# A change to a kernel

A Trainium2 kernel in Tile. Each change is traced through the code before it is run; then its result is given, and at the end why.

## The inputs

The reference program's inputs, by name, type and shape:

~~~text
L0_attn_hidden_states: float32 [16, 512, 256]
L0_attn_W_in: float32 [256, 1024]
L0_attn_conv_w: float32 [4, 512]
L0_attn_conv_b: float32 [512]
L0_attn_W_x: float32 [512, 48]
L0_attn_W_dt: float32 [16, 512]
L0_attn_b_dt: float32 [512]
L0_attn_A_log: float32 [512, 16]
L0_attn_D: float32 [512]
L0_attn_W_out: float32 [512, 256]
L0_ffn_w_gate: float32 [704, 256]
L0_ffn_w_up: float32 [704, 256]
L0_ffn_w_down: float32 [256, 704]
L1_attn_Wq: float32 [256, 256]
L1_attn_bq: float32 [256]
L1_attn_Wk: float32 [256, 256]
L1_attn_bk: float32 [256]
L1_attn_Wv: float32 [256, 256]
L1_attn_bv: float32 [256]
L1_attn_Wo: float32 [256, 256]
L1_attn_bo: float32 [256]
L1_ffn_base_w: float32 [256, 256]
L1_ffn_base_b: float32 [256]
L1_ffn_lora_A: float32 [256, 8]
L1_ffn_lora_B: float32 [8, 8, 256]
L1_ffn_router_w: float32 [8, 256]
L1_ffn_router_b: float32 [8]
~~~

## The kernel

This version passes the check below. Parts that the changes do not touch are left out, as marked.

~~~python
from contextlib import ExitStack
import concourse.bass as bass
import concourse.tile as tile
from concourse import mybir
from concourse._compat import with_exitstack
from concourse.masks import make_identity
F32 = mybir.dt.float32
BF16 = mybir.dt.bfloat16
AF = mybir.ActivationFunctionType
ALU = mybir.AluOpType
AX = mybir.AxisListType
PSUM = bass.MemoryType.PSUM
P = 128
NB, SEQ, D = 16, 512, 256
NC4 = SEQ // P
KD = D // P
DFF = 704
KF = 6
BLK = 16
DI = 512
NDC = DI // P
NS = 16
DTR = 16
DCONV = 4
NH, HD = 16, 16
NE, NR = 8, 8
NX = NE * NR + 1
EPS = 1e-5
MASKED = -1e30
# ... lines 30 to 61 left out
):
    nc = tc.nc
    const = ctx.enter_context(tc.tile_pool(name="const", bufs=1))
    ident = const.tile([P, P], F32, name="ident")
    make_identity(nc, ident)
    ones = const.tile([1, P], F32, name="ones")
    nc.gpsimd.memset(ones, 1.0)
    eps = const.tile([P, 1], F32, name="eps")
    nc.gpsimd.memset(eps, EPS)
    xs = []
    for b in range(NB):
        xb = const.tile([P, NC4, D], F32, name=f"x{b}", tag=f"x{b}")
        xs.append(xb)
    def load_x(b):
        nc.sync.dma_start(out=xs[b], in_=hidden[b].rearrange("(c p) d -> p c d", p=P))
    def store_x(b):
        nc.sync.dma_start(out=out[b].rearrange("(c p) d -> p c d", p=P), in_=xs[b])
    def layernorm(b):
        x = xs[b]
        st = lnp.tile([P, NC4, 6], F32, name="st", tag="st")
        mv = lnp.tile([P, NC4, 2], F32, name="mv", tag="mv")
# ... lines 83 to 85 left out
        sd = lnp.tile([P, NC4], F32, name="sd", tag="sd")
        nc.scalar.activation(sd, mv[:, :, 1], AF.Sqrt, bias=eps)
        rs = lnp.tile([P, NC4], F32, name="rs", tag="rs")
        nc.vector.reciprocal(rs, sd)
        xh = lnp.tile([P, NC4, D], F32, name="xh", tag="xw")
        for c in range(NC4):
            nc.vector.tensor_scalar(
                xh[:, c, :], x[:, c, :], mv[:, c, 0:1], rs[:, c : c + 1],
                op0=ALU.subtract, op1=ALU.mult,
            )
        return xh
    def transpose_seq(xh, dst, psum_pool, tag, order=lambda ins: ins):
        for k in range(KD):
            pt = psum_pool.tile([P, SEQ], F32, name="pt", tag=tag)
            for c in range(NC4):
                order(nc.tensor.transpose(
                    pt[:, c * P : (c + 1) * P], xh[:, c, k * P : (k + 1) * P], ident
                ))
            nc.scalar.copy(dst[:, k, :], pt)
    BIG = float(2 ** 22)
    def quantise(pool, src, dst, n):
# ... lines 107 to 109 left out
        ns = pool.tile([P, nb], F32, name="ns", tag="q_ns")
# ... lines 111 to 114 left out
        ri = pool.tile([P, nb], F32, name="ri", tag="q_ri")
        nc.vector.reciprocal(ri, ns)
        nc.vector.tensor_scalar(ri, ri, 2.0 ** -24 - 1.0, None, op0=ALU.mult)
        v = pool.tile([P, n], F32, name="v", tag="q_v")
        v3 = v.rearrange("p (n k) -> p n k", k=BLK)
        nc.vector.tensor_tensor(
            v3, s3, ri.unsqueeze(2).to_broadcast([P, nb, BLK]), op=ALU.mult
        )
        c = pool.tile([P, n], F32, name="c", tag="q_c")
        nc.scalar.activation(c, v, AF.Abs, scale=BIG)
        yield
        nc.vector.scalar_tensor_tensor(v, c, 1.5 * BIG, v, op0=ALU.max, op1=ALU.add)
        nc.vector.scalar_tensor_tensor(v, c, 1.5 * BIG, v, op0=ALU.max, op1=ALU.subtract)
        nc.vector.tensor_tensor(
            d3, v3, ns.unsqueeze(2).to_broadcast([P, nb, BLK]), op=ALU.mult
        )
    def ffn_weights(wpool):
        wgT = wpool.tile([P, KD, DFF], F32, name="wgT")
        wuT = wpool.tile([P, KD, DFF], F32, name="wuT")
        wdT = wpool.tile([P, KF, D], F32, name="wdT")
        nc.vector.memset(wdT[64:, KF - 1, :], 0.0)
        with tc.tile_pool(name="wq", bufs=1) as wq, tc.tile_pool(
            name="wq_ps", bufs=2, space=PSUM
        ) as wps:
            nfull = DFF // P
            rest = DFF - nfull * P
            for src, dst in ((w_gate, wgT), (w_up, wuT)):
                raw = wq.tile([P, KF, D], F32, name="raw", tag="raw", bufs=2)
# ... lines 143 to 148 left out
                q = wq.tile([P, KF, D], F32, name="q", tag="q", bufs=2)
# ... lines 150 to 154 left out
                for k in range(KD):
                    for c0, c1 in ((0, 4), (4, KF)):
                        pt = wps.tile([P, 4, P], F32, name="pt", tag="pt")
# ... lines 158 to 166 left out
            raw = wq.tile([P, KD, DFF], F32, name="rawd", tag="raw", bufs=2)
            nc.sync.dma_start(out=raw, in_=w_down.rearrange("(c p) k -> p c k", p=P))
            q = wq.tile([P, KD, DFF], F32, name="qd", tag="q", bufs=2)
# ... lines 170 to 174 left out
            for f in range(KF):
                fw = min(P, DFF - f * P)
                pt = wps.tile([P, 4, P], F32, name="pt", tag="pt")
# ... lines 178 to 185 left out
    def ffn_phase(weights, first):
        wgT, wuT, wdT = weights
        HF = DFF // 2
        with tc.tile_pool(name="f", bufs=2) as fp, tc.tile_pool(
            name="f_ps", bufs=2, space=PSUM
        ) as ps:
            xTs, hs, hqs = {}, {}, {}
            def make_x(b):
                xh = layernorm(b)
                xq = fp.tile([P, NC4, D], F32, name="xq", tag="xq")
                yield from quantise(
                    fp, xh.rearrange("p c d -> p (c d)"),
                    xq.rearrange("p c d -> p (c d)"), NC4 * D,
                )
                yield
                xT = fp.tile([P, KD, SEQ], F32, name="xT", tag="xT")
                transpose_seq(xq, xT, ps, "tr")
                xTs[b] = xT
            def make_h(b, pair, j):
                xT, h = xTs[b], hs[b, pair]
                c = pair * 2 + j
                for half in range(2):
                    cols = slice(half * HF, (half + 1) * HF)
                    g = ps.tile([P, HF], F32, name="g", tag="g")
                    u = ps.tile([P, HF], F32, name="u", tag="u")
# ... lines 211 to 216 left out
                    sl = fp.tile([P, HF], F32, name="sl", tag="sl", bufs=3)
                    nc.scalar.activation(sl, g, AF.Silu)
                    nc.vector.tensor_tensor(h[:, j, cols], sl, u, op=ALU.mult)
            def quantise_h(b, pair):
                h = hs.pop((b, pair))
                hq = fp.tile([P, 2, DFF], F32, name="hq", tag="hq")
                hqs[b, pair] = hq
                yield from quantise(
                    fp, h.rearrange("p c f -> p (c f)"),
                    hq.rearrange("p c f -> p (c f)"), 2 * DFF,
                )
            def make_o(b, pair, j):
                hq = hqs[b, pair]
                c = pair * 2 + j
                hT = fp.tile([P, KF, P], F32, name="hT", tag="hT")
                for f0, f1 in ((0, 4), (4, KF)):
                    pt = ps.tile([P, 4, P], F32, name="pt", tag="tr")
# ... lines 234 to 243 left out
                o = ps.tile([P, D], F32, name="o", tag="o")
# ... lines 245 to 254 left out
            if first:
                for b in range(min(3, NB)):
                    load_x(b)
            for _ in make_x(0):
                pass
            units = [(b, pair) for b in range(NB) for pair in range(2)]
            ahead = iter(())
            for n in range(len(units) + 2):
                H = units[n] if n < len(units) else None
                Q = units[n - 1] if 0 <= n - 1 < len(units) else None
                O = units[n - 2] if n >= 2 else None
                if H and H[1] == 0:
                    if first and H[0] + 3 < NB:
                        load_x(H[0] + 3)
                    ahead = make_x(H[0] + 1) if H[0] + 1 < NB else iter(())
                quant = quantise_h(*Q) if Q else iter(())
                if H:
                    hs[H] = fp.tile([P, 2, DFF], F32, name="h", tag="h")
                    make_h(*H, 0)
                next(quant, None)
                if O:
                    make_o(*O, 0)
                next(ahead, None)
                if H:
                    make_h(*H, 1)
                next(quant, None)
                if O:
                    make_o(*O, 1)
                    del hqs[O]
                next(ahead, None)
    def mamba_phase():
        with tc.tile_pool(name="mw", bufs=1) as mw, tc.tile_pool(
            name="m1", bufs=1
        ) as m1, tc.tile_pool(name="m2", bufs=2) as m2, tc.tile_pool(
            name="m_y", bufs=1, space=PSUM
        ) as ps_y, tc.tile_pool(name="m_da", bufs=4, space=PSUM) as ps_da, tc.tile_pool(
            name="m_ps", bufs=2, space=PSUM
        ) as ps, tc.tile_pool(name="m_d", bufs=2, space=bass.MemoryType.DRAM) as md:
            def act(out, in_, func, **kw):
                return tc.keep_in_program_order(nc.scalar.activation(out, in_, func, **kw))
            w_in = mw.tile([P, KD, 2 * DI], F32, name="w_in")
            nc.sync.dma_start(out=w_in, in_=W_in.rearrange("(k p) f -> p k f", p=P))
            w_x = mw.tile([P, NDC, P], F32, name="w_x")
# ... lines 298 to 304 left out
            w_dt = mw.tile([P, DI], F32, name="w_dt")
            nc.vector.memset(w_dt, 0.0)
            nc.sync.dma_start(out=w_dt[:DTR, :], in_=W_dt)
            w_out = mw.tile([P, NDC, D], F32, name="w_out")
            nc.sync.dma_start(out=w_out, in_=W_out.rearrange("(c p) f -> p c f", p=P))
            cw = mw.tile([P, NDC, DCONV], F32, name="cw")
            nc.sync.dma_start(out=cw, in_=conv_wT.rearrange("(c p) k -> p c k", p=P))
            a_neg = mw.tile([P, NDC, NS], F32, name="a_neg")
            nc.sync.dma_start(out=a_neg, in_=A_log.rearrange("(c p) n -> p c n", p=P))
            act(a_neg, a_neg, AF.Exp)
            nc.vector.tensor_scalar(a_neg, a_neg, -1.0, None, op0=ALU.mult)
            vecs = {}
            for name, src in (("cb", conv_b), ("bdt", b_dt), ("dsk", D_skip)):
                t = mw.tile([P, NDC], F32, name=name)
                nc.sync.dma_start(out=t, in_=src.rearrange("(c p) -> p c", p=P))
                vecs[name] = t
            dskd = mw.tile([P, NDC, P], F32, name="dskd")
            cwd = mw.tile([P, NDC, DCONV, P], F32, name="cwd")
            for c in range(NDC):
                nc.vector.tensor_scalar(
                    dskd[:, c, :], ident, vecs["dsk"][:, c : c + 1], None, op0=ALU.mult
                )
                for k in range(DCONV):
                    nc.vector.tensor_scalar(
                        cwd[:, c, k, :], ident, cw[:, c, k : k + 1], None, op0=ALU.mult
                    )
            xps = []
            for i in range(2):
                xp = mw.tile([P, SEQ + DCONV - 1], F32, name=f"xp{i}")
                nc.gpsimd.memset(xp[:, : DCONV - 1], 0.0)
                xps.append(xp)
            state, xTs, zss, rows, norms, bds, xhs = {}, {}, {}, {}, {}, {}, {}
            def mm():
                return ps.tile([P, SEQ], F32, name="p", tag="mm")
            def in_proj(xT, f):
                p = mm()
                for k in range(KD):
                    nc.tensor.matmul(
                        p, lhsT=w_in[:, k, f * P : (f + 1) * P], rhs=xT[:, k, :],
                        start=(k == 0), stop=(k == KD - 1),
                    )
                return p
            def fetch(t):
                b, n = t // (2 * NS), t % NS
                if b < NB:
                    bc = m2.tile([P, 2, SEQ], F32, name="bc", tag="bc", bufs=4)
                    nc.sync.dma_start(
                        out=bc, in_=bds[b][n : n + 1].to_broadcast([P, 2, SEQ])
                    )
                    rows[t] = bc
            def stats(b):
                x = xs[b]
                st = m1.tile([P, NC4, 6], F32, name="st", tag="st")
                mv = m1.tile([P, NC4, 2], F32, name="mv", tag="mv", bufs=2)
                norms[b] = mv
                for c in range(NC4):
                    nc.vector.bn_stats(out=st[:, c, :], in_=x[:, c, :])
                    nc.vector.bn_aggr(out=mv[:, c, :], in_=st[:, c, :])
                    yield
            def log_var(b):
                r = m1.tile([P, NC4], F32, name="r", tag="r", bufs=2)
                act(r, norms[b][:, :, 1], AF.Ln, bias=eps)
                norms[b] = (norms[b], r)
            def norm_scale(b):
                mv, r = norms[b]
                act(r, r, AF.Exp, scale=-0.5)
                v = m1.tile([P, NC4], F32, name="v", tag="v")
                g = m1.tile([P, NC4], F32, name="g", tag="g")
                nm = m1.tile([P, NC4], F32, name="nm", tag="nm", bufs=2)
                nc.gpsimd.tensor_scalar(v, mv[:, :, 1], EPS, None, op0=ALU.add)
                nc.gpsimd.tensor_tensor(g, r, r, op=ALU.mult)
                nc.gpsimd.tensor_tensor(g, g, v, op=ALU.mult)
                nc.gpsimd.tensor_scalar(g, g, -0.5, 1.5, op0=ALU.mult, op1=ALU.add)
                nc.gpsimd.tensor_tensor(r, r, g, op=ALU.mult)
                nc.gpsimd.tensor_tensor(nm, mv[:, :, 0], r, op=ALU.mult)
                nc.gpsimd.tensor_scalar(nm, nm, -1.0, None, op0=ALU.mult)
                norms[b] = (r, nm)
            def normalise(b, c0):
                if c0 == 0:
                    xhs[b] = m1.tile([P, NC4, D], F32, name="xh", tag="xw")
                r, nm = norms[b]
                for c in (c0, c0 + 1):
                    act(
                        xhs[b][:, c, :], xs[b][:, c, :], AF.Identity,
                        bias=nm[:, c : c + 1], scale=r[:, c : c + 1],
                    )
            def prepare(b):
                xh = xhs.pop(b)
                xT = m1.tile([P, KD, SEQ], F32, name="xT", tag="xT")
                def turn(k):
                    p = mm()
                    for c in range(NC4):
                        nc.tensor.transpose(
                            p[:, c * P : (c + 1) * P], xh[:, c, k * P : (k + 1) * P], ident
                        )
                    return p
                p0 = turn(0)
                yield
                act(xT[:, 0, :], p0, AF.Copy)
                p1 = turn(1)
                yield
                act(xT[:, 1, :], p1, AF.Copy)
                if b:
                    act(zss[b - 1], zss[b - 1], AF.Silu)
                yield
                us = [
                    m2.tile([P, 2, SEQ], F32, name="u", tag="u", bufs=3) for _ in range(2)
                ]
                def taps(c, half, p):
                    for k in (2 * half, 2 * half + 1):
                        nc.tensor.matmul(
                            p, lhsT=cwd[:, c, k, :], rhs=xps[c % 2][:, k : k + SEQ],
                            start=(k == 0), stop=(k == DCONV - 1),
                        )
                def to_xp(c, p):
                    act(xps[c % 2][:, DCONV - 1 :], p, AF.Copy)
                def to_u(c, p):
                    act(
                        us[c // 2][:, c % 2, :], p, AF.Identity,
                        bias=vecs["cb"][:, c : c + 1],
                    )
                p0 = in_proj(xT, 0)
                yield
                to_xp(0, p0)
                p1 = in_proj(xT, 1)
                yield
                to_xp(1, p1)
                for c in range(NDC):
                    q = mm()
                    taps(c, 0, q)
                    yield
                    taps(c, 1, q)
                    yield
                    to_u(c, q)
                    if c < 2:
                        p = in_proj(xT, c + 2)
                        yield
                        to_xp(c + 2, p)
                for h in range(2):
                    act(us[h], us[h], AF.Silu)
                o = b >= 2 and out_half(b - 2, 0)
                for _ in range(2):
                    next(o, None) if o else None
                    yield
                if o:
                    next(o, None)
                p = mm()
                for c in range(NDC):
                    nc.tensor.matmul(
                        p, lhsT=w_x[:, c, :], rhs=us[c // 2][:, c % 2, :],
                        start=(c == 0), stop=(c == NDC - 1),
                    )
                    if c == 1:
                        yield
                yield
                proj = m1.tile([P, SEQ], F32, name="proj", tag="proj")
                act(proj, p, AF.Copy)
                bd = md.tile([NS, 2, SEQ], F32, name="bd", tag="bd")
                for i in range(2):
# ... lines 464 to 468 left out
                for h in range(2):
                    dts.append(m2.tile([P, 2, SEQ], F32, name="dt", tag="dt", bufs=3))
                    es.append(m2.tile([P, 2, SEQ], F32, name="dtu", tag="dtu", bufs=3))
                def low(c):
                    p = mm()
                    nc.tensor.matmul(
                        p, lhsT=w_dt[:, c * P : (c + 1) * P], rhs=proj,
                        start=True, stop=True,
                    )
                    return p
                def split(c, p):
                    bdt = vecs["bdt"][:, c : c + 1]
                    act(dts[c // 2][:, c % 2, :], p, AF.Relu, bias=bdt)
                    act(es[c // 2][:, c % 2, :], p, AF.Abs, bias=bdt)
                p = low(0)
                yield
                split(0, p)
                p, q = low(1), low(2)
                yield
                split(1, p)
                split(2, q)
                p = low(3)
                yield
                split(3, p)
                for h in range(2):
                    act(es[h], es[h], AF.Exp, scale=-1.0)
                o = b >= 2 and out_half(b - 2, 1)
                if o:
                    next(o)
                yield
                if o:
                    next(o, None)
                p = in_proj(xT, NDC)
                lgs = []
                for h in range(2):
                    lg = m2.tile([P, 2, SEQ], F32, name="lg", tag="lg")
                    act(lg, es[h], AF.Ln, bias=1.0)
                    lgs.append(lg)
                if b + 1 < NB:
                    log_var(b + 1)
                    norm_scale(b + 1)
                state[b] = (us, dts, es)
                t = tail(b, 0, lgs)
                next(t)
                yield
                if o:
                    next(o, None)
                zs = m2.tile([P, NDC, SEQ], F32, name="zs", tag="zs")
                zss[b] = zs
                for c in range(NDC):
                    act(zs[:, c, :], p, AF.Copy)
                    if c < NDC - 1:
                        p = in_proj(xT, NDC + c + 1)
                    next(t, None)
                    yield
                if b + 1 < NB:
                    normalise(b + 1, 0)
                next(t, None)
                yield
                if b + 1 < NB:
                    normalise(b + 1, 2)
                for _ in t:
                    pass
                tails[b] = tail(b, 1, lgs)
            def tail(b, h, lgs):
                us, dts, es = state[b]
                dt, e, lg, u = dts[h], es[h], lgs[h], us[h]
                w = m1.tile([P, 2, SEQ], F32, name="w", tag="xw")
                act(w, e, AF.Identity, bias=1.0)
                nc.vector.scalar_tensor_tensor(
                    lg, w, 1.0, lg, op0=ALU.is_gt, op1=ALU.mult
                )
                nc.vector.scalar_tensor_tensor(
                    w, w, 1.0, e, op0=ALU.subtract, op1=ALU.subtract
                )
                yield
                for c in range(2):
                    nc.gpsimd.tensor_tensor(
                        lg[:, c, :], lg[:, c, :], w[:, c, :], op=ALU.subtract
                    )
                    yield
                    nc.gpsimd.tensor_tensor(
                        dt[:, c, :], dt[:, c, :], lg[:, c, :], op=ALU.add
                    )
                    yield
                    nc.gpsimd.tensor_tensor(e[:, c, :], dt[:, c, :], u[:, c, :], op=ALU.mult)
                    yield
            def finish_mult(b, half, y):
                cs = slice(2 * half, 2 * half + 2)
                zs = zss[b]
                nc.vector.tensor_tensor(zs[:, cs, :], zs[:, cs, :], y, op=ALU.mult)
            def out_half(b, half):
                zs = zss[b]
                o = ps.tile([P, 2, D], F32, name="o", tag="mm")
                for j in range(2):
                    t = 2 * half + j
                    for c in range(NDC):
                        nc.tensor.matmul(
                            o[:, j, :], lhsT=zs[:, c, t * P : (t + 1) * P],
                            rhs=w_out[:, c, :], start=(c == 0), stop=(c == NDC - 1),
                        )
                    yield
                xc = xs[b][:, 2 * half : 2 * half + 2, :]
                nc.vector.tensor_tensor(xc, xc, o, op=ALU.add)
                if half:
                    del zss[b]
            def close():
                for _ in range(2):
                    yield
                act(zss[NB - 1], zss[NB - 1], AF.Silu)
                for half in range(2):
                    for _ in range(8):
                        yield
                    for _ in out_half(NB - 2, half):
                        yield
            ys, tails = {}, {}
            def weigh(b, half, n, h, bc):
                if n == 0:
                    if ys:
                        (key, y), = ys.items()
                        finish_mult(*key, y)
                        ys.clear()
                    ys[b, half] = ps_y.tile([P, 2, SEQ], F32, name="y", tag="y")
                y = ys[b, half]
                nc.vector.tensor_tensor(
                    h, h, bc[:, 1:2, :].to_broadcast([P, 2, SEQ]), op=ALU.mult
                )
                for j in range(2):
                    if n == 0:
                        nc.tensor.matmul(
                            y[:, j, :], lhsT=dskd[:, 2 * half + j, :],
                            rhs=state[b][0][half][:, j, :], start=True, stop=False,
                        )
                    nc.tensor.matmul(
                        y[:, j, :], lhsT=ident, rhs=h[:, j, :],
                        start=False, stop=(n == NS - 1),
                    )
# ... lines 606 to 608 left out
            norm_scale(0)
            normalise(0, 0)
            normalise(0, 2)
            for _ in stats(1):
                pass
# ... lines 614 to 617 left out
            late = None
            for t in range(2 * NS * NB):
                b, half, n = t // (2 * NS), t // NS % 2, t % NS
                if n == 0 and half == 0:
                    ahead = prepare(b + 1) if b + 1 < NB else close()
                    stat = stats(b + 2) if b + 2 < NB else iter(())
                fetch(t + 2)
                bc = rows.pop(t)
                _, dts, dtus = state[b]
                bx = m2.tile([P, 2, SEQ], F32, name="bx", tag="bx")
                nc.gpsimd.tensor_tensor(
                    bx, dtus[half], bc[:, 0:1, :].to_broadcast([P, 2, SEQ]), op=ALU.mult
                )
                h = m2.tile([P, 2, SEQ], F32, name="h", tag="h", bufs=4)
                for j in range(2):
                    c = 2 * half + j
                    da = ps_da.tile([P, SEQ], F32, name="da", tag="da")
                    act(da, dts[half][:, j, :], AF.Exp, scale=a_neg[:, c, n : n + 1])
                    nc.vector.tensor_tensor_scan(
                        h[:, j, :], da, bx[:, j, :], 0.0, op0=ALU.mult, op1=ALU.add
                    )
                if half == 0 and n < 7:
                    next(tails[b], None)
                if half == 1 and n < NC4:
                    next(stat, None)
                next(ahead, None)
                if late:
                    weigh(*late)
                late = (b, half, n, h, bc)
                if half == 1 and n == NS - 1:
                    for _ in ahead:
                        pass
            weigh(*late)
            finish_mult(NB - 1, 1, ys.pop((NB - 1, 1)))
            for half in range(2):
                for _ in out_half(NB - 1, half):
                    pass
    def lora_weights(wpool):
        W = D + NE + NR
        wx = wpool.tile([P, KD, W], F32, name="lw_x")
# ... lines 658 to 667 left out
        lb = wpool.tile([NX, D], F32, name="lw_B")
# ... lines 669 to 673 left out
        br = wpool.tile([P, NE + NR], F32, name="lw_br")
        nc.vector.memset(br, 0.0)
        nc.sync.dma_start(out=br[:, :NE], in_=router_b.unsqueeze(0).to_broadcast([P, NE]))
        return wx, lb, br
    def lora_phase(weights, last):
        wx, lb, br = weights
        W = D + NE + NR
        with tc.tile_pool(name="l", bufs=2) as lp, tc.tile_pool(
            name="l_b", bufs=2, space=PSUM
        ) as ps_b, tc.tile_pool(name="l_ps", bufs=2, space=PSUM) as ps:
            xhs, xTs, copies = {}, {}, []
            cbs = []
            for i in range(3):
                cb = lp.tile([P, NC4, NX], F32, name=f"cb{i}", tag=f"cb{i}", bufs=1)
                nc.gpsimd.memset(cb[:, :, NE * NR :], 1.0)
                cbs.append(cb)
            def norm(b):
                x = xs[b]
                st = lp.tile([P, NC4, 6], F32, name="st", tag="st")
                mv = lp.tile([P, NC4, 2], F32, name="mv", tag="mv")
# ... lines 694 to 696 left out
                sd = lp.tile([P, NC4], F32, name="sd", tag="sd")
                nc.scalar.activation(sd, mv[:, :, 1], AF.Sqrt, bias=eps)
                rs = lp.tile([P, NC4], F32, name="rs", tag="rs")
                nc.vector.reciprocal(rs, sd)
                nm = lp.tile([P, NC4], F32, name="nm", tag="nm")
# ... lines 702 to 704 left out
                xh = lp.tile([P, NC4, D], F32, name="xh", tag="xw")
                for c in range(NC4):
                    nc.scalar.activation(
                        xh[:, c, :], x[:, c, :], AF.Identity,
                        bias=nm[:, c : c + 1], scale=rs[:, c : c + 1],
                    )
                xhs[b] = xh
            def turn(b):
                xT = lp.tile([P, KD, SEQ], F32, name="xT", tag="xT")
                transpose_seq(xhs.pop(b), xT, ps, "tr")
                xTs[b] = xT
            def base(b):
                xT = xTs.pop(b)
                s = lp.tile([P, NC4, NE + NR], F32, name="s", tag="s")
                for half in range(2):
                    o = ps_b.tile([P, 2, SEQ], F32, name="ob", tag="ob")
                    for j in range(2):
                        c = 2 * half + j
                        for k in range(KD):
                            nc.tensor.matmul(
                                o[:, j, :W], lhsT=xT[:, k, c * P : (c + 1) * P],
                                rhs=wx[:, k, :], start=(k == 0), stop=(k == KD - 1),
                            )
                    nc.vector.tensor_tensor(
                        s[:, 2 * half : 2 * half + 2, :], o[:, :, D:W],
                        br.unsqueeze(1).to_broadcast([P, 2, NE + NR]), op=ALU.add,
                    )
                    xc = xs[b][:, 2 * half : 2 * half + 2, :]
                    nc.vector.tensor_tensor(xc, xc, o[:, :, :D], op=ALU.add)
                lg, mid = s[:, :, :NE], s[:, :, NE:]
                mx = lp.tile([P, NC4], F32, name="mx", tag="mx")
                nc.vector.tensor_reduce(mx, lg, axis=AX.X, op=ALU.max)
                ex = lp.tile([P, NC4, NE], F32, name="ex", tag="ex")
                nc.vector.tensor_tensor(
                    ex, lg, mx.unsqueeze(2).to_broadcast([P, NC4, NE]), op=ALU.subtract
                )
                nc.scalar.activation(ex, ex, AF.Exp)
                nc.vector.tensor_reduce(mx, ex, axis=AX.X, op=ALU.add)
                nc.vector.reciprocal(mx, mx)
                gt = lp.tile([P, NC4, NE], BF16, name="gt", tag="gt")
                nc.vector.tensor_tensor(
                    gt, ex, mx.unsqueeze(2).to_broadcast([P, NC4, NE]), op=ALU.mult
                )
                cb = cbs[b % 3]
                nc.vector.tensor_tensor(
                    cb[:, :, : NE * NR].rearrange("p c (e r) -> p c e r", e=NE),
                    gt.unsqueeze(3).to_broadcast([P, NC4, NE, NR]),
                    mid.unsqueeze(2).to_broadcast([P, NC4, NE, NR]), op=ALU.mult,
                )
            def experts(b):
                cb = cbs[b % 3]
                pt = ps.tile([P, SEQ], F32, name="ct", tag="tr")
# ... lines 757 to 760 left out
                cT = lp.tile([NX, SEQ], F32, name="cT", tag="cT")
                copies.append(nc.scalar.copy(cT, pt[:NX, :]))
                for half in range(2):
                    o = ps.tile([P, 2, D], F32, name="o", tag="o")
# ... lines 765 to 784 left out
    def attn_phase(behind):
        RS, RM = HD, HD + 1
        NJ = NH // 4
        HV = HD + 1
        VW = NH * HV + 16
        EOFF = (0, 512, 1024, 896)
        EW = 1280
        PEAK = (((3, 0),), ((2, 0),), ((1, 0), (0, 2 * P)))
        WEIGH = ((0,), (1,), (2, 3))
        with tc.tile_pool(name="aw", bufs=1) as aw, tc.tile_pool(
            name="a", bufs=2
        ) as ap, tc.tile_pool(name="a_s", bufs=1, space=PSUM) as ps_s, tc.tile_pool(
            name="a_ps", bufs=2, space=PSUM
        ) as ps:
            wp = {}
            for name, w in (("q", Wq), ("k", Wk), ("v", Wv), ("o", Wo)):
                t = aw.tile([P, KD, D], F32, name=f"w{name}")
                nc.sync.dma_start(out=t, in_=w.rearrange("(k p) f -> p k f", p=P))
                wp[name] = t
            bvb = aw.tile([P, D], F32, name="bvb")
            nc.sync.dma_start(out=bvb, in_=bv.unsqueeze(0).to_broadcast([P, D]))
            bob = aw.tile([P, D], F32, name="bob")
            nc.sync.dma_start(out=bob, in_=bo.unsqueeze(0).to_broadcast([P, D]))
            bq_t = aw.tile([P, KD], F32, name="bq_t")
            nc.sync.dma_start(out=bq_t, in_=bq.rearrange("(k p) -> p k", p=P))
            nc.vector.tensor_scalar(bq_t, bq_t, 0.25, None, op0=ALU.mult)
            bk_t = aw.tile([P, KD], F32, name="bk_t")
            nc.sync.dma_start(out=bk_t, in_=bk.rearrange("(k p) -> p k", p=P))
            prow = aw.tile([P, 1], F32, name="prow")
# ... lines 814 to 820 left out
            is_s = aw.tile([P, 1], F32, name="is_s")
            nc.vector.tensor_scalar(is_s, prow, float(RS), None, op0=ALU.is_equal)
            neg_m = aw.tile([P, 1], F32, name="neg_m")
# ... lines 824 to 826 left out
            slope = aw.tile([P, NJ], F32, name="slope")
# ... lines 828 to 833 left out
            pos = aw.tile([P, SEQ], F32, name="pos")
# ... lines 835 to 839 left out
            for i in range(2):
                for j in range(NJ):
                    q = aw.tile([P, SEQ], F32, name=f"q{i}{j}")
# ... lines 843 to 846 left out
                    k = aw.tile([P, SEQ], F32, name=f"k{i}{j}")
# ... lines 848 to 852 left out
            def at(b, j):
                return (b % 2) * NJ + j
            id16 = aw.tile([P, P], BF16, name="id16")
            nc.vector.tensor_copy(id16, ident)
            mask = aw.tile([P, 2, P], BF16, name="mask")
# ... lines 858 to 863 left out
            mask_k = aw.tile([P, 2, P], BF16, name="mask_k")
# ... lines 865 to 871 left out
            for r in range(3):
                if r < 2:
                    mx = aw.tile([P, NC4, 4, 32], F32, name=f"mx{r}")
                    nc.gpsimd.memset(mx, 0.0)
                    mxs.append(mx)
                va = aw.tile([P, NC4, VW], F32, name=f"va{r}")
                nc.gpsimd.memset(va, 1.0)
                vas.append(va)
            def matmul(out, **kw):
                tc.keep_in_program_order(nc.tensor.matmul(out, **kw))
            def transpose(out, in_):
                tc.keep_in_program_order(nc.tensor.transpose(out, in_, ident))
            def project(b):
                x = xs[b]
                st = ap.tile([P, NC4, 6], F32, name="st", tag="st")
                mv = ap.tile([P, NC4, 2], F32, name="mv", tag="mv")
# ... lines 888 to 890 left out
                v = ap.tile([P, NC4], F32, name="v", tag="v")
                g = ap.tile([P, NC4], F32, name="g", tag="g")
                rs = ap.tile([P, NC4], F32, name="rs", tag="rs")
# ... lines 894 to 905 left out
                xh = ap.tile([P, NC4, D], F32, name="xh", tag="xh", bufs=1)
# ... lines 907 to 915 left out
                xT = ap.tile([P, KD, SEQ], F32, name="xT", tag="xT", bufs=1)
                for k in range(KD):
                    p = ps.tile([P, SEQ], F32, name="p", tag="mm")
# ... lines 919 to 924 left out
                for m in range(KD):
                    for name, ring in (("q", qs), ("k", ks)):
                        p = ps.tile([P, SEQ], F32, name="p", tag="mm")
# ... lines 928 to 934 left out
                        r = ap.tile([P, SEQ], F32, name=f"{name}u", tag=f"{name}u")
# ... lines 936 to 950 left out
                for half in range(2):
                    p = ps.tile([P, 2, D], F32, name="p", tag="mm")
# ... lines 953 to 999 left out
            def peak_rows(b, j):
                mx = mxs[(b * NJ + j) % 2]
                p = ps.tile([P, SEQ], F32, name="p", tag="mm")
                for t in range(NC4):
                    transpose(
                        p[:, t * P : (t + 1) * P],
                        mx[:, t, :, :].rearrange("p i e -> p (i e)"),
                    )
                q = ap.tile([P, SEQ], F32, name="qm", tag="qm", bufs=2)
                nc.vector.tensor_tensor(q, qs[at(b, j)], p, op=ALU.add)
                qms[b, j] = q
# ... lines 1011 to 1039 left out
            def apply(b, j, eT, o):
                va = vas[b % 3]
                for c in range(NC4):
                    for i in range(4):
                        h = 4 * j + i
                        matmul(
                            o[32 * i : 32 * i + 32, c * P :],
                            lhsT=va[:, c, h * HV : h * HV + 32],
                            rhs=eT[:, i, EOFF[c] : EOFF[c] + SEQ - c * P],
                            start=(c == 0), stop=(c == NC4 - 1),
                        )
            def divide(j, o, os):
                oT = ap.tile([P, SEQ], F32, name="oT", tag="oT")
                nc.scalar.copy(oT, o)
                yield 0, False
                p = ps.tile([P, NC4, 4, 32], F32, name="p", tag="mm")
# ... lines 1056 to 1060 left out
                ri = ap.tile([P, NC4, 4], F32, name="ri", tag="ri")
# ... lines 1062 to 1068 left out
            def close(b, os):
                oT = ap.tile([P, KD, SEQ], F32, name="oTk", tag="oTk", bufs=1)
                for k in range(KD):
                    p = ps.tile([P, SEQ], F32, name="p", tag="mm")
                    for t in range(NC4):
                        transpose(
                            p[:, t * P : (t + 1) * P], os[:, t, k * P : (k + 1) * P]
                        )
                    nc.scalar.copy(oT[:, k, :], p)
                    yield 2, False
                for half in range(2):
                    r = ps.tile([P, 2, D], F32, name="r", tag="mm")
                    for c in range(2):
                        t = 2 * half + c
                        for k in range(KD):
                            matmul(
                                r[:, c, :], lhsT=oT[:, k, t * P : (t + 1) * P],
                                rhs=wp["o"][:, k, :], start=(k == 0), stop=(k == KD - 1),
                            )
                        if c == 0:
                            yield 3, True
                    xc = xs[b][:, 2 * half : 2 * half + 2, :]
                    nc.vector.tensor_tensor(xc, xc, r, op=ALU.add)
                    yield 3, False
# ... lines 1093 to 1126 left out
            for u in range(len(units) + 2):
                A = units[u] if u < len(units) else None
                C = units[u - 1] if 0 <= u - 1 < len(units) else None
# ... lines 1130 to 1135 left out
                for n, (part, pair) in enumerate(steps):
                    W = C if n else Dn
                    wpart, wpair = steps[n - 1]
                    turns = []
                    if A:
                        sp = ps_s.tile([P, 2, SEQ], F32, name="s", tag="sp", bufs=2)
                        turns.append(peak_score(*A, part, pair, sp))
                    if W:
                        sw = ps_s.tile([P, 2, SEQ], F32, name="s", tag="sw")
# ... lines 1145 to 1151 left out
                    if n == 0:
                        if C:
                            peak_rows(*C)
                            eTs[C] = ap.tile([P, 4, EW], F32, name="eT", tag="eT")
                        if Dn:
                            if Dn[1] == 0:
                                oss[Dn[0]] = ap.tile([P, NC4, D], F32, name="os", tag="os")
                            o = ps.tile([P, SEQ], F32, name="o", tag="mm")
# ... lines 1160 to 1168 left out
    fd = ctx.enter_context(
        tc.tile_pool(name="fd", bufs=1, space=bass.MemoryType.DRAM)
    )
    kept = []
    with tc.tile_pool(name="fw", bufs=1) as fw, tc.tile_pool(name="ln", bufs=2) as lnp:
        weights = ffn_weights(fw)
        for i, w in enumerate(weights):
            d = fd.tile([P, w.shape[1], w.shape[2]], F32, name=f"wd{i}")
# ... lines 1177 to 1180 left out
    with tc.tile_pool(name="fw2", bufs=1) as fw, tc.tile_pool(
        name="ln2", bufs=2
    ) as lnp:
        weights = []
        for i, d in enumerate(kept):
            w = fw.tile([P, d.shape[1], d.shape[2]], F32, name=f"wk{i}")
# ... lines 1187 to 1189 left out
    lw = ctx.enter_context(tc.tile_pool(name="lw", bufs=1))
# ... lines 1191 to 1194 left out
_INS = [
# ... lines 1196 to 1223 left out
_TRANSPOSED = {"L0_attn_conv_w", "L1_ffn_base_w", "L1_ffn_router_w"}
_OUTS = [((NB, SEQ, D), "float32")]
def kernel(**inputs):
# ... lines 1227 to 1233 left out
    for name in _INS:
# ... lines 1235 to 1237 left out
        args.append(
            nc.dram_tensor(
# ... lines 1240 to 1242 left out
    for i, (shape, dtype) in enumerate(_OUTS):
        dt = _mybir.dt.from_np(_np.dtype(dtype))
        args.append(nc.dram_tensor(f"out_{i}_dram", shape, dt, kind="ExternalOutput").ap())
# ... lines 1246 to 1251 left out
~~~

## The check

Each version is built for the chip and then run in the instruction-level simulator with its race detector on. The run must end, and the outputs must be finite and agree with the reference within bounds. A version can fail by a data race, a semaphore race, a deadlock, NaN or inf, wrong values, a read of memory that it has not written, or a refusal by the build. The simulator fills memory that was never written with NaN and refuses most reads of bytes that still belong to an earlier tile. Tile gives a tile its slot at its first write; tiles of one tag take their slots in the order in which the code first writes them, while other ready work may be reordered; a deadlock over slots is found when the kernel is built.

## Change 1, to the kernel above

~~~diff
--- before.py
+++ after.py
@@ -87,7 +87,7 @@
         nc.scalar.activation(sd, mv[:, :, 1], AF.Sqrt, bias=eps)
         rs = lnp.tile([P, NC4], F32, name="rs", tag="rs")
         nc.vector.reciprocal(rs, sd)
-        xh = lnp.tile([P, NC4, D], F32, name="xh", tag="xw")
+        xh = lnp.tile([P, NC4, D], F32, name="xh", tag="xh")
         for c in range(NC4):
             nc.vector.tensor_scalar(
                 xh[:, c, :], x[:, c, :], mv[:, c, 0:1], rs[:, c : c + 1],
@@ -287,9 +287,9 @@
             name="m1", bufs=1
         ) as m1, tc.tile_pool(name="m2", bufs=2) as m2, tc.tile_pool(
             name="m_y", bufs=1, space=PSUM
-        ) as ps_y, tc.tile_pool(name="m_da", bufs=4, space=PSUM) as ps_da, tc.tile_pool(
-            name="m_ps", bufs=2, space=PSUM
-        ) as ps, tc.tile_pool(name="m_d", bufs=2, space=bass.MemoryType.DRAM) as md:
+        ) as ps_y, tc.tile_pool(name="m_h", bufs=1, space=PSUM) as ps_h, tc.tile_pool(
+            name="m_da", bufs=3, space=PSUM
+        ) as ps_da, tc.tile_pool(name="m_ps", bufs=1, space=PSUM) as ps, tc.tile_pool(name="m_d", bufs=2, space=bass.MemoryType.DRAM) as md:
             def act(out, in_, func, **kw):
                 return tc.keep_in_program_order(nc.scalar.activation(out, in_, func, **kw))
             w_in = mw.tile([P, KD, 2 * DI], F32, name="w_in")
@@ -483,13 +483,10 @@
                 p = low(0)
                 yield
                 split(0, p)
-                p, q = low(1), low(2)
-                yield
-                split(1, p)
-                split(2, q)
-                p = low(3)
-                yield
-                split(3, p)
+                for c in range(1, NDC):
+                    p = low(c)
+                    yield
+                    split(c, p)
                 for h in range(2):
                     act(es[h], es[h], AF.Exp, scale=-1.0)
                 o = b >= 2 and out_half(b - 2, 1)
@@ -533,18 +530,22 @@
             def tail(b, h, lgs):
                 us, dts, es = state[b]
                 dt, e, lg, u = dts[h], es[h], lgs[h], us[h]
-                w = m1.tile([P, 2, SEQ], F32, name="w", tag="xw")
-                act(w, e, AF.Identity, bias=1.0)
-                nc.vector.scalar_tensor_tensor(
-                    lg, w, 1.0, lg, op0=ALU.is_gt, op1=ALU.mult
-                )
-                nc.vector.scalar_tensor_tensor(
-                    w, w, 1.0, e, op0=ALU.subtract, op1=ALU.subtract
-                )
+                def rest(c):
+                    w = mm()
+                    act(w, e[:, c, :], AF.Identity, bias=1.0)
+                    nc.vector.scalar_tensor_tensor(
+                        lg[:, c, :], w, 1.0, lg[:, c, :], op0=ALU.is_gt, op1=ALU.mult
+                    )
+                    nc.vector.scalar_tensor_tensor(
+                        e[:, c, :], w, 1.0, e[:, c, :],
+                        op0=ALU.subtract, op1=ALU.subtract,
+                    )
+                rest(0)
                 yield
+                rest(1)
                 for c in range(2):
                     nc.gpsimd.tensor_tensor(
-                        lg[:, c, :], lg[:, c, :], w[:, c, :], op=ALU.subtract
+                        lg[:, c, :], lg[:, c, :], e[:, c, :], op=ALU.subtract
                     )
                     yield
                     nc.gpsimd.tensor_tensor(
@@ -590,8 +591,9 @@
                         ys.clear()
                     ys[b, half] = ps_y.tile([P, 2, SEQ], F32, name="y", tag="y")
                 y = ys[b, half]
+                g = m2.tile([P, 2, SEQ], F32, name="g", tag="g", bufs=4)
                 nc.vector.tensor_tensor(
-                    h, h, bc[:, 1:2, :].to_broadcast([P, 2, SEQ]), op=ALU.mult
+                    g, h, bc[:, 1:2, :].to_broadcast([P, 2, SEQ]), op=ALU.mult
                 )
                 for j in range(2):
                     if n == 0:
@@ -600,7 +602,7 @@
                             rhs=state[b][0][half][:, j, :], start=True, stop=False,
                         )
                     nc.tensor.matmul(
-                        y[:, j, :], lhsT=ident, rhs=h[:, j, :],
+                        y[:, j, :], lhsT=ident, rhs=g[:, j, :],
                         start=False, stop=(n == NS - 1),
                     )
             for _ in stats(0):
@@ -615,7 +617,6 @@
                 pass
             for t in range(2):
                 fetch(t)
-            late = None
             for t in range(2 * NS * NB):
                 b, half, n = t // (2 * NS), t // NS % 2, t % NS
                 if n == 0 and half == 0:
@@ -628,7 +629,7 @@
                 nc.gpsimd.tensor_tensor(
                     bx, dtus[half], bc[:, 0:1, :].to_broadcast([P, 2, SEQ]), op=ALU.mult
                 )
-                h = m2.tile([P, 2, SEQ], F32, name="h", tag="h", bufs=4)
+                h = ps_h.tile([P, 2, SEQ], F32, name="h", tag="h")
                 for j in range(2):
                     c = 2 * half + j
                     da = ps_da.tile([P, SEQ], F32, name="da", tag="da")
@@ -641,13 +642,10 @@
                 if half == 1 and n < NC4:
                     next(stat, None)
                 next(ahead, None)
-                if late:
-                    weigh(*late)
-                late = (b, half, n, h, bc)
+                weigh(b, half, n, h, bc)
                 if half == 1 and n == NS - 1:
                     for _ in ahead:
                         pass
-            weigh(*late)
             finish_mult(NB - 1, 1, ys.pop((NB - 1, 1)))
             for half in range(2):
                 for _ in out_half(NB - 1, half):
@@ -702,7 +700,7 @@
                 nc.vector.scalar_tensor_tensor(
                     nm, mv[:, :, 0], -1.0, rs, op0=ALU.mult, op1=ALU.mult
                 )
-                xh = lp.tile([P, NC4, D], F32, name="xh", tag="xw")
+                xh = lp.tile([P, NC4, D], F32, name="xh", tag="xh")
                 for c in range(NC4):
                     nc.scalar.activation(
                         xh[:, c, :], x[:, c, :], AF.Identity,
~~~

### Trace

1. Hunks in order.
 - `layernorm`: tag of `xh` in `lnp` goes from "xw" to "xh", size unchanged.
 - Pools: `ps_h` (bufs=1) is new, `ps_da` goes 4 to 3, `ps` ("mm") goes 2 to 1. All are PSUM.
 - `low`/`split`: `low(1), low(2)` held together becomes one tile at a time.
 - `tail`: `w` moves from `m1` tag "xw" to `mm()`, one [P, SEQ] tile per `c`. The difference is written into `e`, and GpSimd reads `e` instead of `w`.
 - `weigh`: new SBUF tile `g`, tag "g", bufs=4; the product and the matmul `rhs` use it.
 - Main loop: `h` moves to `ps_h`, and `late` goes away, so `weigh` runs in the same trip.
 - `norm`: tag of `xh` in `lp` goes from "xw" to "xh".

2. PSUM count. [P, 2, SEQ] F32 is 2*512*4 = 4096 bytes, two banks; [P, SEQ] is one. Before: y 2, da 4, mm 2, total 8. After: y 2, h 2, da 3, mm 1, total 8. The Trainium skill's PSUM page gives 8 banks of 2 KiB per partition, so the pools fit exactly.

3. SBUF in `m2`. `h` leaves with 4 x 4096 bytes and `g` enters with 4 x 4096. In `m1`, tag "xw" keeps the 4096-byte `xh`. Net growth there is zero. The two renamed tags outside this phase keep the size of `xh`. Whether an unseen line shares the old tag is not shown (`layernorm` and `norm` are partly left out), and nothing is rested on it.

4. Are the new operands legal? `tensor_tensor_scan` has out `h` in PSUM as F32, `da` in PSUM and `bx` in SBUF: one tensor input from PSUM. In `weigh`, `h` is PSUM and `bc` SBUF, and the output `g` is SBUF, as a matmul operand must be. In `rest`, `w` is the only PSUM input and the other is `lg` or `e` in SBUF. GpSimd now gets `lg`, `e`, `dt`, `u`, `bx`, `dtus`, all SBUF. Each is legal on the access tables of the Trainium skill's PSUM page.

5. Are the values of `tail` kept? Old: `w = e + 1`, `lg = (w > 1) * lg`, `w = (w - 1) - e`, then `lg - w`. New: the same formulas, with the last difference in `e[:, c, :]`. Within `tail`, the old `e` is needed only by `act(w, e[:, c, :], ...)` and by the in-place subtraction itself. Afterwards `e[:, c, :]` is replaced by `dt * u`. The same slices feed the same results, so no wrong value arises here.

6. Can single-buffered `h` stop the loop? Trip t writes `h[:, 0]` and `h[:, 1]` by scans, and `weigh` reads `h` into `g` on VectorE in the same trip. Trip t+1's scan waits for that read. The read needs `bc`, already fetched, and a slot of `g`, whose reader is a TensorE matmul of four trips before. That matmul needs `y`, whose slot at n == 0 waits for `finish_mult`, which is issued just before the new `y` is made. No loop closes among these. The matmuls for n == 0 still set `start=True` through `dskd` before the `ident` ones. `h` alone costs overlap only.

7. `low`/`split` with one "mm" slot: `p = low(c)`, yield, `split(c, p)`, then the next `low`. Each tile's readers are written before the next tile's first write. Closed by the new `for c in range(1, NDC)` body.

8. Which places hold an "mm" tile while another is made? Follow `prepare(b)` near its end, for instance b = 0:
 `p = in_proj(xT, NDC)` — TensorE writes p and takes the only slot.
 `act(lg, es[h], AF.Ln, bias=1.0)` twice, then `log_var`, `norm_scale`.
 `t = tail(b, 0, lgs)` and `next(t)`, which runs `rest(0)`: `w = mm()` and `act(w, e[:, c, :], AF.Identity, bias=1.0)`.
 yield, and only then, in `for c in range(NDC)`, `act(zs[:, c, :], p, AF.Copy)`.
 So `w` is first written after `p` is written and before the only reader of `p` is issued.

9. Could the reader of `p` be moved ahead of the write to `w`? Both go through the helper `act`, which returns `tc.keep_in_program_order(nc.scalar.activation(...))`. On ScalarE the write of `w` is therefore fixed before the Copy of `p`. The write of `w` needs the "mm" slot, which `p` gives up only once that Copy is done. The Copy cannot issue before the write of `w`. The wait closes on itself.

10. Could `w` be given the slot before `p`? Tiles of one tag are first written in code order, and `in_proj(xT, NDC)` writes `p` first. Even with the order turned, `w` would be ahead of `p` against that rule. With two slots in the old pool, and the old `w` in `m1`, this did not arise: `p` held one and nothing in `tail` asked for another.

11. Is it limited to one place? The `zs` loop repeats it. After `act(zs[:, 0, :], p)`, `p = in_proj(xT, NDC + 1)` retakes the slot, and `next(t, None)` then runs `rest(1)`, whose `act(w, ...)` precedes `act(zs[:, 1, :], p)`. The main loop does it again. At half 0, n = 0, `next(tails[b], None)` runs `rest(0)`, then `next(ahead, None)` runs `turn(0)` and yields with `p0` live. At n = 1 `next(tails[b], None)` runs `rest(1)` before `act(xT[:, 0, :], p0, AF.Copy)`. All have the same form.

12. `out_half` also uses tag "mm" across yields. At the first site, `next(o, None)` is drained twice up to its yields: `o` is fully written by its second `next`, but its VectorE add is issued at a third, after `p = in_proj(xT, NDC)` for b >= 2. There TensorE's matmul into `p` waits for the add of `o`. The add runs on VectorE and needs only the matmuls of `o`. But the ACT write of `w`, waiting on `p`, lies between. It adds nothing to the certainty of step 9.

13. Does anything before that site fail? The earlier part of `prepare`, `turn`, `in_proj`/`to_xp` and `taps`/`to_u`, always reads the tile before the next `mm()`. Lines 464 to 468 and 606 to 617 are left out, but `tails[b]` and `zss[b]` are set only inside `prepare`, so `prepare(0)` must run before trip 0, and the site of step 8 is in it for every b.

14. Weighing. Space, operand rules and values close in steps 2 to 6. The circle of step 9 needs no timing: one slot, one tag order, one program-ordered engine. It holds on every schedule and is met while slots are assigned at the build. The forecast is a deadlock over the "mm" slot, between `act(w, ...)` in `rest` and `act(zs[:, 0, :], p, AF.Copy)`.

Verdict before the run: it deadlocks (chance of passing: 3 in 100).

### Result

The version deadlocked.

~~~text
DeadlockException: Deadlock detected!
Tile y_4487 (needed by I-4490, InstMatmult from kernel.py::600) is waiting for a slot of tag 'y' (without tag= or offset=, a tile's tag is its name) of pool 'm_y' (bufs=1); all of that tag's slots are held by y_4177.
Tile bc_4210 (needed by I-4211, InstDMACopy from kernel.py::351) is waiting for a slot of tag 'bc' (without tag= or offset=, a tile's tag is its name) of pool 'm2' (bufs=4); all of that tag's slots are held by bc_4152, bc_4154, bc_4156, bc_4184.
Tile p_4119 (needed by I-4120, InstActivation from kernel.py::294) is waiting for a slot of tag 'mm' of pool 'm_ps' (bufs=1); all of that tag's slots are held by p_4099.
Tile v_5332 (needed by I-5335, InstTensorScalarPtr from kernel.py::374) is waiting for a slot of tag 'v' (without tag= or offset=, a tile's tag is its name) of pool 'm1' (bufs=1); all of that tag's slots are held by v_4658.
Tile mv_5818 (needed by I-5820, InstBNStatsAggregate from kernel.py::362) is waiting for a slot of tag 'mv' (without tag= or offset=, a tile's tag is its name) of pool 'm1' (bufs=2); all of that tag's slots are held by mv_4483, mv_5143.
Tile st_6492 (needed by I-6494, InstBNStats from kernel.py::361) is waiting for a slot of tag 'st' (without tag= or offset=, a tile's tag is its name) of pool 'm1' (bufs=1); all of that tag's slots are held by st_5817.
If the tiles on a line above must be live at the same time, raise bufs= for their tag or give some of them another tag.
  line 1244, in kernel: with _tile.TileContext(nc) as tc:
~~~

## Trying a fix

Steps 8 to 11 found this fault. `p_4119`, written by `I-4120` through the `act` helper, is `w`, since `mm()` names its tiles `p`; `p_4099` holds the one `m_ps` slot. `w` needs another tag. Step 12's late add of `o` also leaves two "mm" tiles open.

~~~diff
--- before.py
+++ after.py
@@ -496,4 +496,6 @@
                 if o:
                     next(o, None)
+                if o:
+                    next(o, None)
                 p = in_proj(xT, NDC)
                 lgs = []
@@ -509,6 +511,4 @@
                 next(t)
                 yield
-                if o:
-                    next(o, None)
                 zs = m2.tile([P, NDC, SEQ], F32, name="zs", tag="zs")
                 zss[b] = zs
@@ -532,5 +532,5 @@
                 dt, e, lg, u = dts[h], es[h], lgs[h], us[h]
                 def rest(c):
-                    w = mm()
+                    w = ps_da.tile([P, SEQ], F32, name="w", tag="da")
                     act(w, e[:, c, :], AF.Identity, bias=1.0)
                     nc.vector.scalar_tensor_tensor(
~~~

`w` now rotates with `da`: each earlier tile of that tag has its scan or its two subtract and compare reads written before the slot is reused. `p` no longer bars `w`, and `o` is added before `p` is made. PSUM stays at 2 + 2 + 3 + 1 = 8 banks. The remaining risk is a circle between `da`, single `h` and `y`, or one in the left-out lines; the printed waits all point backwards, so passing is likely. Chance of passing: 88 in 100.

The patched version passed the check.

The pass confirms that `w` in tag "da", together with the earlier add of `o`, ends the deadlock and that the pool totals fit. It cures the fault for the check; the patched version was not run on a chip. The earlier add of `o` was not tested alone, so its need is unproven. The change's single "mm" slot, PSUM `h` and `g` all remain.

## Why change 1 failed

A slot is freed only after its tile's last access, here its last reader. If an engine kept in program order must first write another tile of that tag, one slot can never serve both. The rule rests on `keep_in_program_order`, bufs=1 and the message. Before the change, `m_ps` had two slots and `w` lay in `m1` under another tag, so `tail` asked for no "mm" slot.

On a chip. The build stops while the instructions are being ordered, so no program exists and nothing reaches a chip.

The trace in hindsight. Steps 8 to 10 decided it, and the message and the pass bear them out.

Step 13 is false in "Lines 464 to 468 and 606 to 617 are left out": only 606 to 608 and 614 to 617 are; `norm_scale(0)`, both `normalise` calls and the `stats(1)` loop are printed between. Its inference that `prepare(0)` precedes trip 0 rests partly on left-out lines. Its "always reads the tile before the next `mm()`" holds within `prepare` taken alone, as in `prepare(0)`; in the main loop, step 11 rightly shows `rest(1)` calling `mm()` while `p0` of `turn(0)` still awaits its Copy.

The further sites named in step 11 were not run on their own. The patched version mends them all, since every `rest` call takes its tile from tag "da". The wait of step 12 now points backwards, as the add of `o` is now written before `p`. Space and operand legality are supported by the pass, which keeps the pools and leaves `w` in PSUM.

To carry over. When a tag has only one slot, list each place that creates a tile of that tag while an earlier one still awaits its last reader. If the new tile's writer precedes that reader on an engine kept in program order, the slot can never be freed.
